# Moving the split of the last-layer weight and the second pair's x parts between the opening windows, with a second set of chunk buffers and a new step order for the closing window

A Trainium2 kernel in Tile, reviewed for correctness before it was run.

## The reference

~~~python
import numpy as np
import jax
import jax.numpy as jnp
def _softmax(x, axis=-1):
    return jax.nn.softmax(x, axis=axis)
def _gelu(x):
    return jax.nn.gelu(x, approximate=True)
def _silu(x):
    return jax.nn.silu(x)
def _sigmoid(x):
    return jax.nn.sigmoid(x)
def _layernorm(x, axis=-1, eps=1e-5):
    m = jnp.mean(x, axis=axis, keepdims=True)
    v = jnp.var(x, axis=axis, keepdims=True)
    return (x - m) / jnp.sqrt(v + eps)
def _scatter_add(tgt, idx, src, axis=0):
    return tgt.at[idx].add(src)
def _segment_sum(src, seg, n):
    return jax.ops.segment_sum(src, seg, n)
kernel_name = 'mk_adj_resnorm_d2_adj_512_afa544'
def setup_inputs(seed: int = 0):
    np.random.seed(seed)
    _w = jnp.asarray
    def _rec_inputs():
        import jax
        import jax.numpy as jnp
        _gk = jax.random.key(seed)
        x = -0.0002928 + 1 * jax.random.normal(jax.random.fold_in(_gk, 1), (64, 256, 512), jnp.float32)
        _a = jax.random.bernoulli(jax.random.fold_in(_gk, 2), 0.125, (256, 256))
        _af = _a.astype(jnp.float32)
        adj = _af
        return x, adj
    x, adj = _rec_inputs()
    def _L0_gnn_setup():
        import jax, jax.numpy as jnp
        import numpy as np
        B, N, D, H = (4, 2048, 512, 8)
        HD = D // H
        key = jax.random.key(seed)
        ks = jax.random.split(key, 10)
        x = jax.random.normal(ks[0], (B, N, D), dtype=jnp.float32)
        adj = (jax.random.uniform(ks[1], (N, N)) < 0.1).astype(jnp.float32)
        s = 1.0 / np.sqrt(D)
        Wq = jax.random.normal(ks[2], (D, D), dtype=jnp.float32) * s
        Wk = jax.random.normal(ks[3], (D, D), dtype=jnp.float32) * s
        Wv = jax.random.normal(ks[4], (D, D), dtype=jnp.float32) * s
        Wo = jax.random.normal(ks[5], (D, D), dtype=jnp.float32) * s
        bq = jnp.zeros((D,), jnp.float32)
        bk = jnp.zeros((D,), jnp.float32)
        bv = jnp.zeros((D,), jnp.float32)
        bo = jnp.zeros((D,), jnp.float32)
        return {'x': x, 'adj': adj, 'Wq': Wq, 'bq': bq, 'Wk': Wk, 'bk': bk, 'Wv': Wv, 'bv': bv, 'Wo': Wo, 'bo': bo}
    _L0_gnn_all = _L0_gnn_setup()
    _L0_gnn_in = {k: v for k, v in _L0_gnn_all.items() if k in ('Wq', 'bq', 'Wk', 'bk', 'Wv', 'bv', 'Wo', 'bo', )}
    del _L0_gnn_all
    def _L1_gnn_setup():
        import jax, jax.numpy as jnp
        import numpy as np
        B, N, D, O = (8, 4096, 512, 512)
        key = jax.random.key(seed)
        k1, k2, k3, k4 = jax.random.split(key, 4)
        x = jax.random.normal(k1, (B, N, D), dtype=jnp.float32)
        adj = jax.random.uniform(k2, (N, N), dtype=jnp.float32)
        weight = jax.random.normal(k3, (D, O), dtype=jnp.float32) * 0.02
        bias = jax.random.normal(k4, (O,), dtype=jnp.float32) * 0.02
        return {'x': x, 'adj': adj, 'weight': weight, 'bias': bias}
    _L1_gnn_all = _L1_gnn_setup()
    _L1_gnn_in = {k: v for k, v in _L1_gnn_all.items() if k in ('weight', 'bias', )}
    del _L1_gnn_all
    return {
        "x": x,
        "adj": adj,
        "L0_gnn_Wq": _L0_gnn_in["Wq"],
        "L0_gnn_bq": _L0_gnn_in["bq"],
        "L0_gnn_Wk": _L0_gnn_in["Wk"],
        "L0_gnn_bk": _L0_gnn_in["bk"],
        "L0_gnn_Wv": _L0_gnn_in["Wv"],
        "L0_gnn_bv": _L0_gnn_in["bv"],
        "L0_gnn_Wo": _L0_gnn_in["Wo"],
        "L0_gnn_bo": _L0_gnn_in["bo"],
        "L1_gnn_weight": _L1_gnn_in["weight"],
        "L1_gnn_bias": _L1_gnn_in["bias"],
    }
def reference(x, adj, L0_gnn_Wq, L0_gnn_bq, L0_gnn_Wk, L0_gnn_bk, L0_gnn_Wv, L0_gnn_bv, L0_gnn_Wo, L0_gnn_bo, L1_gnn_weight, L1_gnn_bias):
    import jax
    import jax.numpy as jnp
    def _L0_gnn_ref(x, adj, Wq, bq, Wk, bk, Wv, bv, Wo, bo):
        import jax, jax.numpy as jnp
        import numpy as np
        B, N, D, H = (4, 2048, 512, 8)
        HD = D // H
        b, n, d = x.shape
        q = (x @ Wq + bq).reshape(b, n, H, HD)
        k = (x @ Wk + bk).reshape(b, n, H, HD)
        v = (x @ Wv + bv).reshape(b, n, H, HD)
        scores = jnp.einsum('bqhd,bkhd->bhqk', q, k) / jnp.sqrt(jnp.float32(HD))
        scores = scores + (1.0 - adj)[None, None, :, :] * -1000000000.0
        attn = jax.nn.softmax(scores, axis=-1)
        out = jnp.einsum('bhqk,bkhd->bqhd', attn, v).reshape(b, n, d)
        return out @ Wo + bo
    def _L1_gnn_ref(x, adj, weight, bias):
        import jax, jax.numpy as jnp
        import numpy as np
        B, N, D, O = (8, 4096, 512, 512)
        y = jnp.einsum('nm,bmd->bnd', adj, x)
        out = jnp.einsum('bnd,do->bno', y, weight) + bias
        return out
    x = _layernorm(x + _L0_gnn_ref(x, adj, L0_gnn_Wq, L0_gnn_bq, L0_gnn_Wk, L0_gnn_bk, L0_gnn_Wv, L0_gnn_bv, L0_gnn_Wo, L0_gnn_bo), axis=-1)
    x = _layernorm(x + _L1_gnn_ref(x, adj, L1_gnn_weight, L1_gnn_bias), axis=-1)
    return x
~~~

## The kernel before

This version passed the check below.

~~~python
import math
from contextlib import ExitStack
import concourse.bass as bass
import concourse.tile as tile
from concourse import mybir
from concourse.masks import make_identity
F32 = mybir.dt.float32
F32R = mybir.dt.float32r
I32 = mybir.dt.int32
AF = mybir.ActivationFunctionType
OP = mybir.AluOpType
AX = mybir.AxisListType
P = 128
H = 8
EPS = 1e-5
FINE = 4096.0
MASKED = -1000000000.0
RANGE = 1e15
def tile_adj_resnorm(tc, x, adj, wq, bq, wk, bk, wv, bv, wo, bo, w1, b1, out):
    good = fast(tc, x, adj, wq, bq, wk, bk, wv, bv, wo, bo, w1, b1, out)
    with tc.If(good < P):
        general(tc, x, adj, wq, bq, wk, bk, wv, bv, wo, bo, w1, b1, out)
def fast(tc, x, adj, wq, bq, wk, bk, wv, bv, wo, bo, w1, b1, out):
    nc = tc.nc
    B, N, D = x.shape
    HD = D // H
    DC = D // P
    NC = N // P
    NP = B // 2
    HF = D // 2
    assert B % 2 == 0 and B > 2 and D == 512 and N == 256 and HD == 64
    qscale = 1.0 / math.sqrt(HD)
    xc = x.rearrange("(t b) (c p) d -> t b c p d", b=2, p=P)
    xb = x.rearrange("(t b) (m i) (d q j) -> t d q i (b m) j", b=2, i=32, d=DC, q=4)
    xr = x.rearrange("(t b) (c p) d -> t p b c d", b=2, p=P)
    outr = out.rearrange("(t b) (c p) d -> t b p c d", b=2, p=P)
    ctx = ExitStack()
    pool = lambda name, bufs, **kw: ctx.enter_context(tc.tile_pool(name=name, bufs=bufs, **kw))
    cpool = pool("consts", 1)
    xpool = pool("xp", 1)
    stage = pool("stage", 4)
    parts = pool("parts", 4)
    chunks = pool("chunks", 3)
    differences = pool("differences", 4)
    wring = pool("wr", 6)
    scratch = pool("scratch", 1, space=bass.MemoryType.DRAM)
    rpool = pool("rp", 2)
    one = pool("one", 1)
    qk = pool("qk", 3)
    four = pool("four", 4)
    small = pool("small", 2)
    ps_at = pool("ps_at", 4, space=bass.MemoryType.PSUM)
    ps_mm = pool("ps_mm", 4, space=bass.MemoryType.PSUM)
    XC, R, XF, XG, XL, XD, Q, K, V, E, SM, O, HL, Y, ST, CP, CUT = ({} for _ in range(17))
    def load_x(p, i):
        if p < NP:
            t = XC[p, i] = stage.tile([P, D], F32, name="x")
            for q in range(4):
                nc.sync.dma_start(t[q * 32:(q + 1) * 32].rearrange("i (m j) -> i m j", j=32), xb[p, i, q])
    def load_r(p):
        if p < NP:
            t = rpool.tile([P, 2, NC, D], F32, name="r")
            nc.sync.dma_start(t, xr[p])
            R[p] = [t[:, b] for b in range(2)]
    ones = cpool.tile([P, 32], F32, name="ones")
    nc.gpsimd.memset(ones, 1.0)
    for i in range(4):
        t = XC[0, i] = four.tile([P, D], F32, name="v")
        nc.sync.dma_start(t, xc[0, i // 2, i % 2])
    ident = one.tile([P, P], F32, name="zc")
    make_identity(nc, ident)
    def by_partition(b, name):
        t = cpool.tile([P, DC], F32, name=name)
        nc.sync.dma_start(t, b.rearrange("(c p) -> p c", p=P))
        return t
    def on_all(b, name):
        t = cpool.tile([P, D], F32, name=name)
        nc.sync.dma_start(t, b.partition_broadcast(P))
        return t
    SOURCE = dict(v=wv, q=wq, k=wk, o=wo, l=w1)
    WP, SCRATCH, RAW = {}, {}, {}
    STREAM = [(name, p, i) for w in range(1, NP - 1) for name, p in
              (("o", w - 1), ("v", w + 1), ("q", w + 1), ("k", w + 1),
               *([("l", w - 1)] if w < NP - 2 else [("o", w), ("l", w - 1)])) for i in range(3)]
    def load_w(n=1):
        for _ in range(n):
            if STREAM:
                name, p, i = STREAM.pop(0)
                t = wring.tile([P, DC, D], F32R, name="wr")
                nc.gpsimd.dma_start(t, SCRATCH[name, i])
                WP[name, p, i] = t
    def raw_weight(name, tiles, queue):
        for i in range(3):
            SCRATCH[name, i] = scratch.tile([P, DC, D], F32, name=f"{name}{i}")
        n = DC // len(tiles)
        for i, t in enumerate(tiles):
            for k in range(n):
                RAW[name, i * n + k] = t[:, k]
            w = SOURCE[name][i * n * P:(i + 1) * n * P]
            if name == "o":
                for a in range(n):
                    queue.dma_start(t[:, a], w.rearrange("(h a i) e -> a h i e", h=4, a=2)[a])
            else:
                queue.dma_start(t, w.rearrange("(c p) e -> p c e", p=P))
    def split_w(name, k):
        high, low, diff = (parts.tile([P, D], F32R, name=n) for n in ("high", "low", "diff"))
        cut = one.tile([P, D], F32, name="cut")
        cut_low(RAW[name, k], cut, low)
        difference(RAW[name, k], low, diff)
        nc.scalar.activation(high, cut, AF.Copy)
        nc.scalar.activation(low, low.bitcast(F32), AF.Copy, scale=FINE)
        nc.scalar.activation(diff, diff.bitcast(F32), AF.Copy, scale=-1 / FINE)
        for i, part in enumerate((high, low, diff)):
            nc.sync.dma_start(SCRATCH[name, i][:, k], part.bitcast(F32))
    LOADS = [(1 + n // 4, n % 4) for n in range(4 * NP - 4)]
    def load_next():
        if LOADS:
            load_x(*LOADS.pop(0))
    def cut_low(a, cut, low):
        nc.vector.tensor_scalar(cut.bitcast(I32), a.bitcast(I32), -int(FINE), None, op0=OP.bitwise_and)
        nc.vector.tensor_tensor(low, a, cut, op=OP.subtract)
    def difference(a, low, diff):
        nc.vector.scalar_tensor_tensor(diff, low.bitcast(F32), -(FINE + 1), a, op0=OP.mult, op1=OP.add)
    raw_weight("v", [four.tile([P, 2, D], F32, name="o") for _ in range(2)], nc.scalar)
    nc.scalar.activation(small.tile([P, 1], F32, name="table"), ones[:, 0:1], AF.Exp)
    whole = lambda: [rpool.tile([P, DC, D], F32, name="r")]
    raw_weight("q", whole(), nc.sync)
    bq_s, bk_s = by_partition(bq, "bq"), by_partition(bk, "bk")
    raw_weight("k", whole(), nc.sync)
    adj_s = one.tile([P, NC, N], F32, name="sm")
    nc.sync.dma_start(adj_s, adj.rearrange("(c p) m -> p c m", p=P))
    for _ in range(4):
        load_next()
    bv_s = cpool.tile([P, DC], F32, name="bv")
    for d in range(DC):
        nc.sync.dma_start(bv_s[:, d:d + 1], bv.rearrange("(g h a i u) -> g a h i u", h=4, a=2, i=32, u=1)[d // 2, d % 2])
    bo_s, b1_s = on_all(bo, "bo"), on_all(b1, "b1")
    power = cpool.tile([P, 4], F32, name="power")
    nc.gpsimd.memset(power, -0.5)
    adjT = cpool.tile([P, NC, N], F32R, name="adjT")
    mask = adjT.bitcast(F32)
    acc = cpool.tile([P, N // 32], F32, name="acc")
    def adj_t():
        pt = ps_mm.tile([P, NC, N], F32, name="mm")
        for mc in range(NC):
            for c in range(NC):
                nc.tensor.transpose(pt[:, mc, c * P:(c + 1) * P], adj_s[:, c, mc * P:(mc + 1) * P], ident)
        nc.vector.tensor_copy(adjT, pt)
        square = one.tile([P, NC, N], F32, name="vc")
        nc.vector.tensor_tensor(square, adj_s, adj_s, op=OP.mult)
        nc.vector.tensor_tensor(square, square, adj_s, op=OP.not_equal)
        nc.vector.memset(acc, 0.0)
        nc.vector.tensor_reduce(acc[:, 0:1], square, AX.XY, OP.max)
        nc.vector.tensor_scalar(acc, acc, RANGE * RANGE, None, op0=OP.mult)
    def bv_wo():
        wide = one.tile([P, DC, P], F32, name="vc")
        nc.vector.tensor_copy(wide, bv_s[:, :, None].to_broadcast([P, DC, P]))
        pm = ps_mm.tile([P, D], F32, name="mm")
        for d in range(DC):
            nc.tensor.matmul(pm, wide[:, d, :], RAW["o", d], start=d == 0, stop=d == DC - 1)
        nc.vector.tensor_tensor(bo_s, bo_s, pm, op=OP.add)
    due = []
    def later(n, f, *args):
        due.append([n, f, args])
    def tick():
        for d in due:
            d[0] -= 1
        ready = [d for d in due if d[0] <= 0]
        due[:] = [d for d in due if d[0] > 0]
        for _, f, args in ready:
            f(*args)
    BANKS = {}
    def x_t(p, i):
        xs = XC.pop((p, i))
        if p == 0:
            pt = ps_mm.tile([P, DC, P], F32, name="mm")
            if i == 0:
                for d in range(DC):
                    if d % 2 == 0:
                        t = qk.tile([P, 2, D], F32, name="kT")
                    XF[p, d] = t[:, d % 2]
            for d in range(DC):
                nc.tensor.transpose(pt[:, d, :], xs[:, d * P:(d + 1) * P], ident)
            for d in range(DC):
                to = XF[p, d][:, i * P:(i + 1) * P]
                if d % 2:
                    nc.scalar.activation(to, pt[:, d], AF.Copy)
                else:
                    nc.vector.tensor_copy(to, pt[:, d])
        else:
            if p > 1:
                XF[p, i] = xpool.tile([P, D], F32, name="xT")
                XC[p, i] = xs
            elif i % 2 == 0:
                t = four.tile([P, 2, D], F32, name="o")
                XF[p, i], XF[p, i + 1] = t[:, 0], t[:, 1]
            nc.vector.transpose(XF[p, i], xs)
            if p == 1:
                load_next()
    def x_parts(p, k):
        XG[p, k], XL[p, k] = (parts.tile([P, D], F32R, name=n) for n in ("high", "low"))
        cut_low(XF[p, k], XC[p, k], XL[p, k])
        later(1, x_high, p, k)
    def x_diff(p, k):
        XD[p, k] = parts.tile([P, D], F32R, name="diff")
        difference(XF.pop((p, k)), XL[p, k], XD[p, k])
    def x_high(p, k):
        nc.scalar.activation(XG[p, k], XC.pop((p, k)), AF.Copy)
        load_next()
    def chunk_parts(name, p, j):
        a = (O if name == "o" else Y)[p, j // 2][:, j % 2].rearrange("p k i -> p (k i)")
        cut = one.tile([P, D], F32, name="cut")
        high, low = (chunks.tile([P, D], F32R, name=n) for n in ("chigh", "clow"))
        diff = differences.tile([P, D], F32R, name="cdiff")
        cut_low(a, cut, low)
        difference(a, low, diff)
        CP[name, p, j] = high, low, diff
        CUT[name, p, j] = cut
        later(1, chunk_high, name, p, j)
    def chunk_high(*chunk):
        if chunk in CUT:
            nc.scalar.activation(CP[chunk][0], CUT.pop(chunk), AF.Copy)
    def operands(name, p, j, i, k):
        if (name, p, i) in WP:
            w = WP[name, p, i][:, k]
            rows = CP[name, p, j][i][:, k * P:(k + 1) * P] if name in "ol" else (XG, XL, XD)[i][p, k]
        else:
            w, rows = RAW[name, k], XF[p, k]
        if name in "vqk":
            return (rows[:, j * P:(j + 1) * P], w) if name == "v" else (w[:, j * P:(j + 1) * P], rows)
        return rows, w
    def part_product(pm, name, p, j, i):
        begins = (name, p, 1) in WP
        for k in range(DC):
            nc.tensor.matmul(pm, *operands(name, p, j, i, k), start=k == 0 and i == begins, stop=k == DC - 1,
                             skip_group_check=True)
    def near(name, p, j):
        chunk_high(name, p, j)
        pm = BANKS[name, p, j] = ps_mm.tile([P, D], F32, name="mm")
        if (name, p, 1) in WP:
            part_product(pm, name, p, j, 1)
        part_product(pm, name, p, j, 0)
        if (name, p, 1) in WP:
            nc.scalar.activation(pm, pm, AF.Copy, scale=1 + 1 / FINE)
    def far(name, p, j):
        pm = BANKS.pop((name, p, j))
        if (name, p, 2) in WP:
            part_product(pm, name, p, j, 2)
        b, c = divmod(j, 2)
        if name in "ol":
            r = R[p][b][:, c]
            if p < NP - 2:
                if j == 0:
                    ST[p, name] = small.tile([P, 4], F32, name="sums")
                nc.vector.scalar_tensor_tensor(r, pm, 1.0, r, op0=OP.mult, op1=OP.add, accum_out=ST[p, name][:, j:j + 1])
                if j == 3:
                    norm(p, name)
            else:
                nc.vector.tensor_tensor(r, r, pm, op=OP.add)
                norm_tile(p, name, j)
        elif name == "v":
            if c == 0:
                V[p, b] = four.tile([P, NC, D], F32, name="v")
            nc.scalar.activation(V[p, b][:, c], pm, AF.Copy)
        else:
            T, bias = (K, bk_s) if name == "k" else (Q, bq_s)
            if c == 0:
                T[p, b] = qk.tile([P, 2, 2, N], F32, name=name + "T")
            nc.scalar.activation(T[p, b][:, c].rearrange("p b i -> p (b i)"), pm, AF.Identity, bias=bias[:, j:j + 1])
    UNITS = [(g, b) for g in range(2) for b in range(2)]
    def scores(p, u):
        g, b = UNITS[u]
        for kc in range(NC):
            sc = [ps_at.tile([P, 2, N], F32, name="at") for s in range(2)]
            for a in range(2):
                for s in range(2):
                    r = slice(s * HD, (s + 1) * HD)
                    nc.tensor.matmul(sc[s][:, a, :], K[p, g][r, a, b, kc * P:(kc + 1) * P], Q[p, g][r, a, b, :],
                                     start=True, stop=True)
            e = E[p, u, kc] = one.tile([P, 2, 2, N], F32, name=f"e{kc}")
            for s in range(2):
                nc.scalar.activation(e[:, s], sc[s], AF.Exp, scale=qscale)
            later(1 + kc, masked, p, u, kc)
    def masked(p, u, kc):
        e = E[p, u, kc].rearrange("p s a n -> p (s a) n")
        nc.vector.tensor_tensor(e, e, mask[:, kc:kc + 1, :].to_broadcast([P, 4, N]), op=OP.mult)
        if kc:
            later(1, summed, p, u)
    def summed(p, u):
        sm = SM[p, u] = one.tile([P, 2, 2, N], F32, name="sm")
        nc.vector.tensor_tensor(sm, E[p, u, 0], E[p, u, 1], op=OP.add)
    def values(p, u):
        g, b = UNITS[u]
        if g == 0:
            O[p, b] = four.tile([P, NC, DC, P], F32, name="o")
        while (p, u) not in SM:
            tick()
        e = [E.pop((p, u, kc)) for kc in range(NC)]
        sm = SM.pop((p, u))
        at = ps_at.tile([P, 2, N], F32, name="at")
        for h in range(4):
            nc.tensor.matmul(at[h * 32:(h + 1) * 32, 0, :], ones, sm[:, h % 2, h // 2, :], start=True, stop=True)
        zc = one.tile([P, N], F32, name="zc")
        nc.scalar.activation(zc, at[:, 0, :], AF.Copy)
        at = ps_at.tile([P, 2, N], F32, name="at")
        for a in range(2):
            for kc in range(NC):
                for h in range(4):
                    col = g * HF + h * HD + a * 32
                    nc.tensor.matmul(at[h * 32:(h + 1) * 32, a, :], V[p, b][:, kc, col:col + 32],
                                     e[kc][:, h % 2, h // 2, :], start=kc == 0, stop=kc == NC - 1)
        vc = one.tile([P, 2, N], F32, name="vc")
        nc.scalar.activation(vc, at, AF.Copy)
        divided(p, u, vc, zc)
    def divided(p, u, vc, zc):
        g, b = UNITS[u]
        z = one.tile([P, N], F32, name="z")
        nc.vector.transpose(z, zc)
        z1 = z.rearrange("p (j k) -> p j k", k=32)[:, :, 0]
        rz = small.tile([P, N // 32], F32, name="rz")
        nc.vector.reciprocal(rz, z1)
        rs = one.tile([P, N], F32, name="zc")
        nc.vector.transpose(rs, rz[:, :, None].to_broadcast([P, N // 32, 32]))
        nc.vector.tensor_tensor(O[p, b][:, :, 2 * g:2 * g + 2].rearrange("p c a i -> p a c i"),
                                vc.rearrange("p a (c i) -> p a c i", c=NC),
                                rs.rearrange("p (c i) -> p c i", c=NC)[:, None].to_broadcast([P, 2, NC, P]), op=OP.mult)
        seen = small.tile([P, N // 32], F32, name="seen")
        nc.gpsimd.tensor_tensor(seen, rz, z1, op=OP.add)
        nc.gpsimd.tensor_tensor(acc, acc, seen, op=OP.add)
    def biased(p, b, bias):
        nc.vector.tensor_tensor(R[p][b], R[p][b], bias[:, None, :].to_broadcast([P, NC, D]), op=OP.add)
    def with_bo(p, b):
        biased(p, b, bo_s)
    def norm(p, name):
        mean = small.tile([P, 4], F32, name="mean")
        nc.vector.tensor_scalar(mean, ST.pop((p, name)), -1 / D, None, op0=OP.mult)
        squares = small.tile([P, 4], F32, name="squares")
        for j in range(4):
            later(1 + j // 2, squared, p, j, mean, squares)
        later(2, inverse_roots, p, name, mean, squares)
    def squared(p, j, mean, squares):
        waste = one.tile([P, D], mybir.dt.bfloat16, name="z")
        nc.scalar.activation(waste, R[p][j // 2][:, j % 2], AF.Square, bias=mean[:, j:j + 1], accum_out=squares[:, j:j + 1])
    def inverse_roots(p, name, mean, squares):
        nc.vector.tensor_scalar(squares, squares, 1 / D, EPS, op0=OP.mult, op1=OP.add)
        rstd = small.tile([P, 4], F32, name="rstd")
        nc.gpsimd.tensor_tensor(rstd, squares, power, op=OP.pow)
        later(1, less_of, p, name, 0, mean, rstd)
    def norm_tile(p, name, j):
        st = small.tile([P, nc.vector.BN_STATS_DIM], F32, name="st")
        nc.vector.bn_stats(st, R[p][j // 2][:, j % 2])
        mv = small.tile([P, nc.vector.BN_AGGR_DIM], F32, name="mv")
        nc.vector.bn_aggr(mv, st)
        ve = small.tile([P, 1], F32, name="ve")
        nc.vector.tensor_scalar(ve, mv[:, 1:2], EPS, None, op0=OP.add)
        rstd = small.tile([P, 1], F32, name="rstd1")
        nc.gpsimd.tensor_tensor(rstd, ve, power[:, 0:1], op=OP.pow)
        mean = small.tile([P, 1], F32, name="mean1")
        nc.vector.tensor_scalar(mean, mv[:, 0:1], -1.0, None, op0=OP.mult)
        later(1, less_of, p, name, j, mean, rstd)
    def less_of(p, name, j, mean, rstd):
        n = rstd.shape[1]
        less = small.tile([P, n], F32, name=f"less{n}")
        nc.vector.tensor_tensor(less, mean, rstd, op=OP.mult)
        for i in range(n):
            later(1 + i // 2, normed, p, name == "l", j + i, rstd[:, i:i + 1], less[:, i:i + 1])
    def normed(p, layer, j, rstd, less):
        b, c = divmod(j, 2)
        r = R[p][b][:, c]
        nc.scalar.activation(r, r, AF.Identity, scale=rstd, bias=less)
        if layer and p >= NP - 2:
            nc.sync.dma_start(outr[p, b, :, c], r)
        elif layer and c:
            nc.sync.dma_start(outr[p, b], R[p][b])
        if layer and j == 3:
            R.pop(p)
            if p + 2 < NP - 1:
                load_r(p + 2)
        if layer == 0 and c and (b == 0 or p >= NP - 2):
            for half in range(2):
                later(1 + half, halves, p, b, half)
    def halves(p, b, half):
        if p < NP - 2 or b == 0:
            hl = one.tile([P, 2, NC, HF], F32R, name=f"hl{half}")
        else:
            hl = qk.tile([P, 2, NC, HF], F32R, name=("qT", "kT")[half])
        HL[p, b, half] = hl
        r = R[p][b][:, :, half * HF:(half + 1) * HF]
        nc.scalar.activation(hl[:, 0], r, AF.Copy)
        nc.vector.tensor_tensor(hl[:, 1], r, hl[:, 0].bitcast(F32), op=OP.subtract)
    def adj_x(p, i):
        b, half = divmod(i, 2)
        if half == 0:
            Y[p, b] = four.tile([P, NC, DC, P], F32, name="o")
        while (p, b, half) not in HL:
            tick()
        hl = HL.pop((p, b, half))
        pm = ps_mm.tile([P, 2, N], F32, name="mm")
        for j in range(2):
            for mc in range(NC):
                for i in range(2):
                    nc.tensor.matmul(pm[:, j, :], hl[:, i, mc, j * P:(j + 1) * P], adjT[:, mc, :],
                                     start=mc == 0 and i == 0, stop=mc == NC - 1 and i == 1)
        nc.scalar.activation(Y[p, b][:, :, 2 * half:2 * half + 2].rearrange("p c j i -> p j c i"), pm.rearrange("p j (c i) -> p j c i", c=NC), AF.Copy)
        if half:
            later(1, biased, p, b, b1_s)
        if p < NP - 2 and b == 0:
            later(1, halves, p, 1, half)
    LAGGED = []
    def caught_up(n=0):
        while len(LAGGED) > n:
            name, p, j = LAGGED.pop(0)
            far(name, p, j)
            if j == 3 and (name, p, 2) in WP:
                load_w()
    def block(name, p, j):
        near(name, p, j)
        if j == 3 and (name, p, 0) in WP:
            load_w(2)
        LAGGED.append((name, p, j))
        caught_up(2 if (name, p, 0) in WP else 0)
    def between(w):
        ahead, behind = w + 1, w - 1
        b = lambda name: [(block, name, behind if name in "ol" else ahead, j) for j in range(4)]
        v, q, k, o, l = (b(n) for n in "vqkol")
        c = lambda name, p: [(chunk_parts, name, p, j) for j in range(4)]
        y = [(adj_x, behind, i) for i in range(4)]
        bo_steps = [(with_bo, w, b) for b in range(2)]
        x_steps = [(x_t, w + 2, i) for i in range(4) if w + 2 < NP]
        x1 = [[s for f in (x_t, x_parts) for s in [(f, w + 2, i)] if w + 2 < NP] for i in range(4)]
        x2 = [[(x_diff, w + 2, i)] if w + 2 < NP else [] for i in range(4)]
        slot, f1 = [None], [(caught_up, 1)]
        f0 = [(caught_up,)]
        split = lambda name: [(split_w, name, i) for i in range(4)]
        mixed = lambda m, n: [s for pair in zip(m, n) for s in pair]
        halves_tiles = lambda: [one.tile([P, 2, D], F32, name=f"hl{i}") for i in range(2)]
        if w == -1:
            return [(x_t, 0, i) for i in range(4)] + mixed(v, split("v")) + mixed(q, split("q")) + [(adj_t,)] + \
                mixed(k, x_steps)
        if w == 0:
            raw_weight("o", halves_tiles(), nc.sync)
            PENDING[:] = [s for m, n in zip(x1, x2) for s in m + n]
            return slot + mixed(v, split("k")) + slot + q[:3] + split("o") + [(bv_wo,), (load_w, 3)] + \
                [(lambda: raw_weight("l", halves_tiles(), nc.sync),)] + slot + q[3:] + k[:2] + split("l") + \
                [(load_r, 0)] + slot + k[2:] + bo_steps + c("o", w)[:2] + \
                [(load_w, 3), (load_r, 1)]
        co, cl = c("o", behind), c("l", behind)
        seq = slot + co[2:3] + o[:1] + f1 + co[3:] + o[1:2] + PENDING[:6] + o[2:] + PENDING[6:] + f1 + slot + f0 + v + q[:1] + slot + q[1:2] + f1 + \
            y[:1] + f0 + y[1:2] + q[2:3] + (cl[:2] if w < NP - 2 else []) + y[2:3] + f0 + y[3:] + q[3:] + \
            (cl[2:3] if w < NP - 2 else []) + k[:1] + bo_steps + slot + k[1:2]
        PENDING[:] = x1[3] + x2[3]
        if w == NP - 2:
            co = c("o", w)
            return seq + k[2:3] + co[:1] + k[3:] + co[1:2] + [(block, "o", w, 0)] + cl[:1] + [(block, "o", w, 1)] + cl[1:2]
        seq += k[2:] + x1[0] + l[:1] + f1 + x2[0] + x1[1] + x2[1] + l[1:2] + cl[3:] + \
            l[2:3] + c("o", w)[:1] + x1[2] + x2[2] + l[3:] + f1 + c("o", w)[1:2]
        return seq
    PENDING = []
    def slot(before, unit):
        if before[0] >= 0:
            values(*before)
        scores(*unit)
    def steps(seq, units):
        for step in seq:
            if step is None:
                before = units.pop(0)
                step = slot, before, units[0]
            f, *args = step
            f(*args)
            if f in (block, slot, adj_x, values, split_w):
                tick()
    def window(w):
        steps(between(w), [(w - 1, 3)] + [(w, u) for u in range(4)])
    def last_window():
        p, q = NP - 2, NP - 1
        for name, r in (("o", p), ("l", p - 1)):
            for i in range(3):
                for to in range(r + 1, NP):
                    WP[name, to, i] = WP[name, r, i]
        def rows_of_q():
            R[q] = [four.tile([P, NC, D], F32, name="v") for b in range(2)]
            for b in range(2):
                nc.sync.dma_start(R[q][b], xr[q][:, b])
        pairs = {"r": p - 1, "p": p, "q": q}
        def some(what):
            for word in what.split():
                if word == "slot":
                    yield None
                elif word == "f":
                    yield (caught_up,)
                elif word[0] == "y":
                    yield from ((caught_up,), *((adj_x, pairs[word[1]], 2 * int(word[2]) + i) for i in range(2)))
                else:
                    yield chunk_parts if word[0] == "c" else block, word[-3], pairs[word[-2]], int(word[-1])
        bo_steps = [(with_bo, q, b) for b in range(2)]
        seq = [None, (rows_of_q,), *some("lr0 cop2 lr1 cop3 op2 clr2 op3 clr3 f slot yp0 lr2 yp1"), *bo_steps,
               *some("slot coq0 lr3 coq1 oq0 clp0 oq1 clp1 f slot lp0 clp2 lp1 clp3 yq0"), (values, q, 3),
               *some("lp2 coq2 lp3 coq3 oq2 clq0 oq3 f clq1 lq0 lq1 yq1 clq2 clq3 lq2 lq3 f")]
        steps(seq, [(p, 3), (q, 0), (q, 2), (q, 1), (q, 3)])
        while due:
            tick()
    with tc.manual_schedule(engines={mybir.EngineType.PE, mybir.EngineType.DVE}):
        window(-1)
    with tc.manual_schedule(engines={mybir.EngineType.PE}):
        window(0)
    with tc.manual_schedule(engines={mybir.EngineType.PE, mybir.EngineType.Activation, mybir.EngineType.DVE}):
        for w in range(1, NP - 1):
            window(w)
    with tc.manual_schedule(engines={mybir.EngineType.PE}):
        last_window()
    good = one.tile([P, N // 32], F32, name="good")
    nc.vector.tensor_scalar(good, acc, RANGE, None, op0=OP.is_le)
    least = one.tile([P, 1], F32, name="least")
    nc.vector.tensor_reduce(least, good, AX.X, OP.min)
    count = ps_mm.tile([P, 1], F32, name="mm")
    nc.tensor.matmul(count[0:32], ones, least, start=True, stop=True)
    n_good = one.tile([1, 1], mybir.dt.int32, name="n_good")
    nc.vector.tensor_copy(n_good, count[0:1])
    got = nc.values_load(n_good[0:1, 0:1], min_val=0, max_val=P,
                         skip_runtime_bounds_check_because="it counts partitions")
    ctx.close()
    return got
def general(tc, x, adj, wq, bq, wk, bk, wv, bv, wo, bo, w1, b1, out):
    nc = tc.nc
    B, N, D = x.shape
    DC, NC, G, HG = D // P, N // P, 2, H // 2
    xr = x.rearrange("b (c p) d -> b p c d", p=P)
    outr = out.rearrange("b (c p) d -> b p c d", p=P)
    with ExitStack() as ctx:
        cpool = ctx.enter_context(tc.tile_pool(name="g_consts", bufs=1))
        work = ctx.enter_context(tc.tile_pool(name="g_work", bufs=1))
        small = ctx.enter_context(tc.tile_pool(name="g_small", bufs=2))
        ps_sc = ctx.enter_context(tc.tile_pool(name="g_sc", bufs=1, space=bass.MemoryType.PSUM))
        ps_mm = ctx.enter_context(tc.tile_pool(name="g_mm", bufs=2, space=bass.MemoryType.PSUM))
        ident = cpool.tile([P, P], F32, name="g_ident")
        make_identity(nc, ident)
        def weights(w, name):
            t = cpool.tile([P, DC, D], F32, name=name)
            nc.sync.dma_start(t, w.rearrange("(c p) e -> p c e", p=P))
            return t
        def on_all(b, name):
            t = cpool.tile([P, D], F32, name=name)
            nc.sync.dma_start(t, b.partition_broadcast(P))
            return t
        def by_partition(b, name):
            t = cpool.tile([P, DC], F32, name=name)
            nc.sync.dma_start(t, b.rearrange("(c p) -> p c", p=P))
            return t
        wq_s, wk_s, wv_s = weights(wq, "g_wq"), weights(wk, "g_wk"), weights(wv, "g_wv")
        wo_s, w1_s = weights(wo, "g_wo"), weights(w1, "g_w1")
        bq_s, bk_s = by_partition(bq, "g_bq"), by_partition(bk, "g_bk")
        bv_s, bo_s, b1_s = on_all(bv, "g_bv"), on_all(bo, "g_bo"), on_all(b1, "g_b1")
        adj_s = cpool.tile([P, NC, N], F32, name="g_adj")
        nc.sync.dma_start(adj_s, adj.rearrange("(c p) m -> p c m", p=P))
        mask = cpool.tile([P, NC, N], F32, name="g_mask")
        nc.vector.tensor_scalar(mask, adj_s, -1.0, 1.0, op0=OP.mult, op1=OP.add)
        nc.vector.tensor_scalar(mask, mask, MASKED, None, op0=OP.mult)
        adjT = cpool.tile([P, NC, N], F32, name="g_adjT")
        pt = ps_mm.tile([P, NC, N], F32, name="g_mm")
        for mc in range(NC):
            for c in range(NC):
                nc.tensor.transpose(pt[:, mc, c * P:(c + 1) * P], adj_s[:, c, mc * P:(mc + 1) * P], ident)
        nc.vector.tensor_copy(adjT, pt)
        power = cpool.tile([P, 1], F32, name="g_power")
        nc.gpsimd.memset(power, -0.5)
        def flipped(to, rows, c):
            pt = ps_mm.tile([P, DC, P], F32, name="g_mm")
            for d in range(DC):
                nc.tensor.transpose(pt[:, d, :], rows[:, c, d * P:(d + 1) * P], ident)
            nc.vector.tensor_copy(to[:, :, c * P:(c + 1) * P], pt)
        def product(left, right, n):
            pm = ps_mm.tile([P, n], F32, name="g_mm")
            for d in range(DC):
                nc.tensor.matmul(pm, left(d), right(d), start=d == 0, stop=d == DC - 1)
            return pm
        def layer_norm(y, res, pm):
            nc.vector.tensor_tensor(y, pm, res, op=OP.add)
            st = small.tile([P, nc.vector.BN_STATS_DIM], F32, name="g_st")
            nc.vector.bn_stats(st, y)
            mv = small.tile([P, nc.vector.BN_AGGR_DIM], F32, name="g_mv")
            nc.vector.bn_aggr(mv, st)
            ve = small.tile([P, 1], F32, name="g_ve")
            nc.vector.tensor_scalar(ve, mv[:, 1:2], EPS, None, op0=OP.add)
            rstd = small.tile([P, 1], F32, name="g_rstd")
            nc.gpsimd.tensor_tensor(rstd, ve, power, op=OP.pow)
            nc.vector.tensor_scalar(y, y, mv[:, 0:1], rstd, op0=OP.subtract, op1=OP.mult)
        with tc.For_i(0, B, 1) as i:
            X = work.tile([P, NC, D], F32, name="g_x")
            nc.sync.dma_start(X, xr[bass.ds(i, 1)].rearrange("o p c d -> p (o c) d"))
            XT = work.tile([P, DC, N], F32, name="g_xT")
            for c in range(NC):
                flipped(XT, X, c)
            QT = work.tile([P, DC, N], F32, name="g_qT")
            KT = work.tile([P, DC, N], F32, name="g_kT")
            for w, b, to in ((wq_s, bq_s, QT), (wk_s, bk_s, KT)):
                for c in range(DC):
                    pm = product(lambda d: w[:, d, c * P:(c + 1) * P], lambda d: XT[:, d, :], N)
                    nc.vector.tensor_scalar(to[:, c, :], pm, b[:, c:c + 1], None, op0=OP.add)
            nc.vector.tensor_scalar(QT, QT, 1.0 / math.sqrt(D // H), None, op0=OP.mult)
            V = work.tile([P, NC, D], F32, name="g_v")
            for c in range(NC):
                pm = product(lambda d: XT[:, d, c * P:(c + 1) * P], lambda d: wv_s[:, d, :], D)
                nc.vector.tensor_tensor(V[:, c, :], pm, bv_s, op=OP.add)
                nc.vector.tensor_tensor(X[:, c, :], X[:, c, :], bo_s, op=OP.add)
            O = work.tile([P, NC, D], F32, name="g_o")
            for c in range(NC):
                for g in range(G):
                    sc = ps_sc.tile([P, 2, HG // 2, N], F32, name="g_sc")
                    for a in range(HG // 2):
                        for s in range(2):
                            r = slice(s * 64, (s + 1) * 64)
                            nc.tensor.matmul(sc[:, s, a, :], QT[r, g * 2 + a, c * P:(c + 1) * P],
                                             KT[r, g * 2 + a, :], start=True, stop=True)
                    e = work.tile([P, HG, N], F32, name="g_e")
                    nc.vector.tensor_tensor(e, sc.rearrange("p s a n -> p (s a) n"),
                                            mask[:, c:c + 1, :].to_broadcast([P, HG, N]), op=OP.add)
                    top = small.tile([P, HG], F32, name="g_top")
                    nc.vector.tensor_reduce(top, e, AX.X, OP.max, negate=True)
                    total = small.tile([P, HG], F32, name="g_total")
                    for j in range(HG):
                        nc.scalar.activation(e[:, j, :], e[:, j, :], AF.Exp, bias=top[:, j:j + 1],
                                             accum_out=total[:, j:j + 1])
                    rs = small.tile([P, HG], F32, name="g_rs")
                    nc.vector.reciprocal(rs, total)
                    eT = work.tile([P, NC, HG, P], F32, name="g_eT")
                    for kc in range(NC):
                        pt = ps_mm.tile([P, HG, P], F32, name="g_mm")
                        for j in range(HG):
                            nc.tensor.transpose(pt[:, j, :], e[:, j, kc * P:(kc + 1) * P], ident)
                        nc.vector.tensor_copy(eT[:, kc], pt)
                    pv = ps_mm.tile([P, HG, 64], F32, name="g_mm")
                    for j in range(HG):
                        h = g * HG + 2 * (j % 2) + j // 2
                        for kc in range(NC):
                            nc.tensor.matmul(pv[:, j, :], eT[:, kc, j, :], V[:, kc, h * 64:(h + 1) * 64],
                                             start=kc == 0, stop=kc == NC - 1)
                    for j in range(HG):
                        h = g * HG + 2 * (j % 2) + j // 2
                        nc.vector.tensor_scalar(O[:, c, h * 64:(h + 1) * 64], pv[:, j, :], rs[:, j:j + 1], None,
                                                op0=OP.mult)
            for c in range(NC):
                flipped(XT, O, c)
            for c in range(NC):
                pm = product(lambda d: XT[:, d, c * P:(c + 1) * P], lambda d: wo_s[:, d, :], D)
                layer_norm(X[:, c, :], X[:, c, :], pm)
            for d in range(DC):
                pm = ps_mm.tile([P, N], F32, name="g_mm")
                for mc in range(NC):
                    nc.tensor.matmul(pm, X[:, mc, d * P:(d + 1) * P], adjT[:, mc, :], start=mc == 0,
                                     stop=mc == NC - 1)
                nc.vector.tensor_copy(QT[:, d, :], pm)
            for c in range(NC):
                nc.vector.tensor_tensor(X[:, c, :], X[:, c, :], b1_s, op=OP.add)
                pm = product(lambda d: QT[:, d, c * P:(c + 1) * P], lambda d: w1_s[:, d, :], D)
                layer_norm(V[:, c, :], X[:, c, :], pm)
            nc.sync.dma_start(outr[bass.ds(i, 1)].rearrange("o p c d -> p (o c) d"), V)
_INS = ['x', 'adj', 'L0_gnn_Wq', 'L0_gnn_bq', 'L0_gnn_Wk', 'L0_gnn_bk', 'L0_gnn_Wv', 'L0_gnn_bv',
        'L0_gnn_Wo', 'L0_gnn_bo', 'L1_gnn_weight', 'L1_gnn_bias']
_OUTS = [((64, 256, 512), 'float32')]
def kernel(**inputs):
    import numpy as _np
    import concourse.bacc as _bacc
    import concourse.tile as _tile
    from concourse import mybir as _mybir
    from concourse.bass_utils import run_bass_kernel_spmd as _run
    nc = _bacc.Bacc("TRN2", target_bir_lowering=False, num_devices=1)
    arrays, args = {}, []
    for name in _INS:
        a = _np.ascontiguousarray(inputs[name])
        arrays[f"in_{name}_dram"] = a
        args.append(nc.dram_tensor(f"in_{name}_dram", a.shape, _mybir.dt.from_np(a.dtype), kind="ExternalInput").ap())
    for i, (shape, dtype) in enumerate(_OUTS):
        dt = _mybir.dt.from_np(_np.dtype(dtype))
        args.append(nc.dram_tensor(f"out_{i}_dram", shape, dt, kind="ExternalOutput").ap())
    with _tile.TileContext(nc) as tc:
        tile_adj_resnorm(tc, *args)
    r = _run(nc, [arrays], core_ids=[0])
    got = tuple(r.results[0][f"out_{i}_dram"] for i in range(len(_OUTS)))
    return got[0]
~~~

## The change

The change evens out work between the first two windows. The parts of x pair 2 are cut in window 0, and the three-way split of the last weight moves to window 1, interleaved with the V product and using the chunk buffers. At the end, where no x parts are needed any more, the freed `high`/`low`/`diff` buffers serve every second chunk. Chunks in the closing window can then be prepared two at a time, well ahead of the products that read them.

~~~diff
--- before.py
+++ after.py
@@ -102,9 +102,13 @@
                     queue.dma_start(t[:, a], w.rearrange("(h a i) e -> a h i e", h=4, a=2)[a])
             else:
                 queue.dma_start(t, w.rearrange("(c p) e -> p c e", p=P))
     def split_w(name, k):
-        high, low, diff = (parts.tile([P, D], F32R, name=n) for n in ("high", "low", "diff"))
+        if name == "l":
+            high, low = (chunks.tile([P, D], F32R, name=n) for n in ("chigh", "clow"))
+            diff = differences.tile([P, D], F32R, name="cdiff")
+        else:
+            high, low, diff = (parts.tile([P, D], F32R, name=n) for n in ("high", "low", "diff"))
         cut = one.tile([P, D], F32, name="cut")
         cut_low(RAW[name, k], cut, low)
         difference(RAW[name, k], low, diff)
         nc.scalar.activation(high, cut, AF.Copy)
@@ -169,8 +173,10 @@
         due[:] = [d for d in due if d[0] > 0]
         for _, f, args in ready:
             f(*args)
     BANKS = {}
+    DEEP = [("l", NP - 3, 1), ("l", NP - 3, 3)] + [(n, p, j) for n in "ol" for p in (NP - 2, NP - 1) for j in (1, 3)]
+    DEEP.remove(("o", NP - 2, 1))
     def x_t(p, i):
         xs = XC.pop((p, i))
         if p == 0:
             pt = ps_mm.tile([P, DC, P], F32, name="mm")
@@ -209,10 +215,13 @@
         load_next()
     def chunk_parts(name, p, j):
         a = (O if name == "o" else Y)[p, j // 2][:, j % 2].rearrange("p k i -> p (k i)")
         cut = one.tile([P, D], F32, name="cut")
-        high, low = (chunks.tile([P, D], F32R, name=n) for n in ("chigh", "clow"))
-        diff = differences.tile([P, D], F32R, name="cdiff")
+        if (name, p, j) in DEEP:
+            high, low, diff = (parts.tile([P, D], F32R, name=n) for n in ("high", "low", "diff"))
+        else:
+            high, low = (chunks.tile([P, D], F32R, name=n) for n in ("chigh", "clow"))
+            diff = differences.tile([P, D], F32R, name="cdiff")
         cut_low(a, cut, low)
         difference(a, low, diff)
         CP[name, p, j] = high, low, diff
         CUT[name, p, j] = cut
@@ -438,15 +447,14 @@
             return [(x_t, 0, i) for i in range(4)] + mixed(v, split("v")) + mixed(q, split("q")) + [(adj_t,)] + \
                 mixed(k, x_steps)
         if w == 0:
             raw_weight("o", halves_tiles(), nc.sync)
-            PENDING[:] = [s for m, n in zip(x1, x2) for s in m + n]
+            x_all = [s for m, n in zip(x1, x2) for s in m + n]
             return slot + mixed(v, split("k")) + slot + q[:3] + split("o") + [(bv_wo,), (load_w, 3)] + \
-                [(lambda: raw_weight("l", halves_tiles(), nc.sync),)] + slot + q[3:] + k[:2] + split("l") + \
-                [(load_r, 0)] + slot + k[2:] + bo_steps + c("o", w)[:2] + \
-                [(load_w, 3), (load_r, 1)]
+                [(lambda: raw_weight("l", halves_tiles(), nc.sync),)] + slot + q[3:] + k[:2] + x_all[:6] + \
+                [(load_r, 0)] + slot + k[2:] + x_all[6:] + bo_steps + c("o", w)[:2] + [(load_w, 3), (load_r, 1)]
         co, cl = c("o", behind), c("l", behind)
-        seq = slot + co[2:3] + o[:1] + f1 + co[3:] + o[1:2] + PENDING[:6] + o[2:] + PENDING[6:] + f1 + slot + f0 + v + q[:1] + slot + q[1:2] + f1 + \
+        seq = slot + co[2:3] + o[:1] + f1 + co[3:] + o[1:2] + PENDING[:6] + o[2:] + PENDING[6:] + f1 + slot + f0 + (mixed(v, split("l")) if w == 1 else v) + q[:1] + slot + q[1:2] + f1 + \
             y[:1] + f0 + y[1:2] + q[2:3] + (cl[:2] if w < NP - 2 else []) + y[2:3] + f0 + y[3:] + q[3:] + \
             (cl[2:3] if w < NP - 2 else []) + k[:1] + bo_steps + slot + k[1:2]
         PENDING[:] = x1[3] + x2[3]
         if w == NP - 2:
@@ -466,9 +474,9 @@
                 before = units.pop(0)
                 step = slot, before, units[0]
             f, *args = step
             f(*args)
-            if f in (block, slot, adj_x, values, split_w):
+            if f in (block, slot, adj_x, values):
                 tick()
     def window(w):
         steps(between(w), [(w - 1, 3)] + [(w, u) for u in range(4)])
     def last_window():
@@ -492,11 +500,11 @@
                     yield from ((caught_up,), *((adj_x, pairs[word[1]], 2 * int(word[2]) + i) for i in range(2)))
                 else:
                     yield chunk_parts if word[0] == "c" else block, word[-3], pairs[word[-2]], int(word[-1])
         bo_steps = [(with_bo, q, b) for b in range(2)]
-        seq = [None, (rows_of_q,), *some("lr0 cop2 lr1 cop3 op2 clr2 op3 clr3 f slot yp0 lr2 yp1"), *bo_steps,
-               *some("slot coq0 lr3 coq1 oq0 clp0 oq1 clp1 f slot lp0 clp2 lp1 clp3 yq0"), (values, q, 3),
-               *some("lp2 coq2 lp3 coq3 oq2 clq0 oq3 f clq1 lq0 lq1 yq1 clq2 clq3 lq2 lq3 f")]
+        seq = [None, (rows_of_q,), *some("cop2 cop3 lr0 clr2 lr1 clr3 op2 op3 f slot yp0 lr2 yp1"), *bo_steps,
+               *some("slot coq0 coq1 lr3 clp0 clp1 oq0 oq1 f clp2 clp3 slot lp0 lp1 yq0"), (values, q, 3),
+               *some("coq2 coq3 lp2 lp3 clq0 clq1 oq2 oq3 f lq0 lq1 yq1 clq2 clq3 lq2 lq3 f")]
         steps(seq, [(p, 3), (q, 0), (q, 2), (q, 1), (q, 3)])
         while due:
             tick()
     with tc.manual_schedule(engines={mybir.EngineType.PE, mybir.EngineType.DVE}):
~~~

## The check

The check is the build for the chip, then a run in the instruction-level simulator with its race detector on. The run must end, and the outputs must be finite and agree with the reference within bounds. The ways it can end:

A. it passes
B. a data race: two accesses to the same memory (SBUF, PSUM or DRAM) that nothing orders, a PSUM bank conflict among them
C. a semaphore race: a wait that different increments can meet, or an increment or clear that is not ordered with a wait and can change what the wait sees
D. deadlock or hang: instructions wait on each other for ever, whether the build finds the cycle, the simulator stops, or the run times out
E. NaN or inf turns up in an output or on the way
F. wrong values: finite, but they differ from the reference by more than the check allows
G. a read of memory that was never written or still holds another tile's data, or an access out of bounds
H. the build refuses the kernel: no space, an operand or instruction that the hardware rules do not allow, or a check of the builder such as low-precision accumulation
I. the chip stops the program with an error

## The review, before the run

The arithmetic is unchanged, and the pools, tags and tile shapes stay as they were, so space is not at issue. The risk lies in slot rotation against the fixed engine orders. A claim should come after the last use of the tile `bufs` claims back; where it does not, its wait must close no cycle through the fixed engines.

**Raw `l` weight in `hl0`/`hl1` (least trust).** These tiles must be read by all four `split_w("l", k)` before `halves(0, 0, 0)` claims `hl0`, because window 1 fixes PE, ACT and DVE order.
- After the four `o` blocks LAGGED is [o2, o3]. `f1` retires o2, and `f0` runs `far("o", 0, 3)`, which calls `norm`.
- The tick after v0 runs squares 0 and 1. The tick after v1 runs squares 2 and 3 and `inverse_roots`. v2's tick runs `less_of`, and v3's runs `normed` 0 and 1.
- `halves` first fires at q0's tick. The order is v3, tick, split 3, q0, tick, so split 3 comes first.
- This holds only because `split_w` left the tick list. With its ticks, `halves` would land before splits 2 and 3.

**Removed ticks elsewhere.** In window -1 `due` is empty. In window 0, `masked` and `summed` still complete within slot, v0 and v1. `values` also ticks until SM exists.

**Chunk slots in window 1.** `chigh`/`clow` (3) run o0, o1, o2, o3, s0..s3, l0. s0 to s2 take the slots of o1 to o3, whose `near` is done before v. s3 waits only for s0's DMA. `cdiff` (4): s0..s3 take o0..o3, whose `far` is done at `f0`. `cut` is free after o3's `chunk_high` at o1's tick.

**Scratch `l`.** Its writes precede the first `l` load, which q3's `load_w(2)` issues. The DRAM tile orders the two.

**x parts of pair 2.** They follow split `o`, whose slots free on its store DMAs. `xT` (1) turns over after each `x_diff`. `x_high(2,2)` and `x_high(2,3)` fall to window 1's first tick, before v needs them. PENDING is empty in window 1, so nothing runs twice. `load_next` still issues pair 3 before `x_t(3, 0)`.

**First DEEP chunk, (l,29,1) in window 30.** It takes x31,0's slots. Block (o,30,0) retires k2 and block (o,30,1) retires k3, so even `diff` is free. `DEEP.remove(("o", NP - 2, 1))` is needed, since that chunk is cut while k3's `far` is still open.

**Closing window, `parts` (4).** The order is l29,1; o30,3; l29,3; o31,1; l30,1; l30,3; o31,3; l31,1; l31,3. l30,1 follows `far` of l29,1 at `op3`. l30,3 follows the first `f`. o31,3 follows l29,3, retired at `oq1`. l31,1 follows o31,1, retired at the second `f`. l31,3 follows l30,1, retired at `yq0`.

**Closing window, `chunks` and `cdiff`.** l29,2 takes o30,0's `cdiff`, retired inside `lr0`, one step earlier. l30,2 takes `chigh` from l29,2 (`lr2`), and o31,2 takes it from o31,0 (`oq0`). The rest also have more than one step of room.

**Adjacent chunk steps.** `cop2 cop3` share the single `cut`. The second waits for a `chunk_high` traced later, but only PE order is fixed there. Window 0 already ended with such a pair.

**`four` tag `o`.** Y[30,1] takes O[30,1], read by `cop2`/`cop3`. O[31,1] takes Y[29,1], read by `clr2`/`clr3`. Y[31,0] takes O[31,0], read by `coq0`/`coq1`. All readers come earlier.

**PSUM.** At most three product banks of four are open, and `far` is FIFO.

**Data order.** `coq0` follows `values(31, 2)` and `coq2` follows `values(31, 3)`. `clp2` follows `yp1` and `clq0` follows `yq0`. Every j of l29, o30, o31, l30 and l31 appears once and in order. `biased` precedes each last `far`.

**Numerics.** Parts have the same dtype, scales and order in `CP`, and the same sums.

Chances: A 0.88, B 0.01, C 0.01, D 0.05, E 0.005, F 0.015, G 0.01, H 0.015, I 0.005.

Forecast: A

## The result

The version passed the check.

## An earlier try

An earlier version of this change deadlocked:

~~~text
DeadlockException: Deadlock detected!
Tile x_1617 (needed by I-1618, InstDMACopy from kernel.py::59) is waiting for a slot of tag 'x' (without tag= or offset=, a tile's tag is its name) of pool 'stage' (bufs=4); all of that tag's slots are held by x_847, x_853, x_973, x_979.
Tile r_1986 (needed by I-1987, InstDMACopy from kernel.py::63) is waiting for a slot of tag 'r' (without tag= or offset=, a tile's tag is its name) of pool 'rp' (bufs=2); all of that tag's slots are held by r_790, r_913.
Tile wr_1352 (needed by I-1353, InstDMACopy from kernel.py::90) is waiting for a slot of tag 'wr' (without tag= or offset=, a tile's tag is its name) of pool 'wr' (bufs=6); all of that tag's slots are held by wr_1052, wr_1054, wr_1130, wr_1243, wr_1245, wr_911.
Tile hl1_1230 (needed by I-1231, InstActivation from kernel.py::398) is waiting for a slot of tag 'hl1' (without tag= or offset=, a tile's tag is its name) of pool 'one' (bufs=1); all of that tag's slots are held by hl1_690.
[cut]
~~~

From that version to this one:

~~~diff
--- before.py
+++ after.py
@@ -475,7 +475,7 @@
                 step = slot, before, units[0]
             f, *args = step
             f(*args)
-            if f in (block, slot, adj_x, values, split_w):
+            if f in (block, slot, adj_x, values):
                 tick()
     def window(w):
         steps(between(w), [(w - 1, 3)] + [(w, u) for u in range(4)])
~~~

## Which parts matter

Each of these was run through the same check:

- the change without its part at lines 106 to 106 (from `high, low, diff = (parts.tile([P, D], F32R, name=n) for n in ("high", `) of the kernel before: deadlocked ("DeadlockException: Deadlock detected! / Tile x_1617 (needed by I-1618, InstDMACopy from kernel.py::59) is waiting for a slot of tag 'x' (without tag= or offset=, a tile's tag is its name) of pool 'stage' (bufs=4); all of that tag's slots are held by x_847, x_853, x_973, x_979. / Tile r_1986 (needed by I-1987, InstDMACopy from kernel.py::63) is waiting for a slot of tag 'r' (without tag= or offset=, a tile's tag is its name) of pool 'rp' (bufs=2); all of that tag's slots are held by r_790, r_913.")
- the change without its part at lines 213 to 214 (from `high, low = (chunks.tile([P, D], F32R, name=n) for n in ("chigh", "clo`) of the kernel before: passed the check

## Why

Two runs decide the risky places. Both concern the split of the last weight, which moved from window 0 to window 1.

**Raw weight in `hl0` and `hl1`.** `raw_weight("l", halves_tiles(), nc.sync)` puts k = 0, 1 in `hl0` and k = 2, 3 in `hl1`, each a tag with one slot. `split_w("l", 0)` and `split_w("l", 1)` are the last readers of `hl0`; splits 2 and 3 are the last readers of `hl1`. The next owners are the `halves` calls for pair 0.

The ticks set when those calls are traced. `f0` runs `far("o", 0, 3)`, which calls `norm`. Counting ticks from there:
- Ticks 1 and 2 run the squares and `inverse_roots`.
- Tick 3 runs `less_of`.
- Tick 4 runs `normed` for j = 0, 1.
- Tick 5 runs `halves(0, 0, 0)` and tick 6 runs `halves(0, 0, 1)`.

In this version only the v blocks tick during `mixed(v, split("l"))`. Four ticks have passed when split 3 is traced. `hl0` is claimed at q0's tick and `hl1` one tick later, both after every split.

The earlier try differed only in `if f in (block, slot, adj_x, values, split_w):`. There split 2's own tick was the sixth. In code order the claim of `hl1` by `halves(0, 0, 1)` then stands before split 3, which still has to read the old `hl1`. PE, Activation and DVE run in code order in window 1. The `Copy` in `halves` waits for the slot on Activation. The subtract in `halves` waits for that `Copy` on DVE, and split 3's `cut_low` stands behind the subtract. The message agrees: `hl1_1230 (needed by I-1231, InstActivation from kernel.py::398)` waits while `hl1_690` holds the slot. The claims of `hl1` are, in code order, raw `o`, raw `l` and then the `halves` tiles. `hl1_690` precedes `r_790`, the tile of `load_r(0)`, so it is a raw tile, and the one just before the first `halves` claim is the raw `l` tile. The waits on `x`, `r` and `wr` are read here as consequences.

**Buffers of the split.** The parts of x pair 2 are now cut in window 0, so from window 1's first tick on they fill all four slots of `high`, `low` and `diff`. Their readers are the v, q and k products of window 1. `if name == "l":` sends the split to `chunks` and `differences` instead. Without that part the build deadlocked. Split 0 stands after v0, and its claim of `low` would stand before the k blocks that last read the x parts. DVE and Activation would stop there, and the product banks would no longer be emptied. The lines shown from that run name only `x` and `r`, so this chain is read from the code.

In the chunk buffers the splits fit. `cdiff` has four slots, held by o0 to o3, and `f0` traces the last `far` before split 0. For `chigh` and `clow`, splits 0 to 2 follow the `near` of o1 to o3, and split 3 needs only split 0's store. Placing the splits before `f0` would have put the last `cdiff` claim in front of o3's `far` (not run).

**Scratch.** The first load of `l` is issued by q3's `load_w(2)`, after all four splits. Splits traced after that load would leave it reading unwritten scratch (not run).

**Closing window.** The second set of buffers was not needed to pass the check: without the `DEEP` branch in `chunk_parts` the kernel also passed. The adjacent pairs such as `cop2 cop3` share one `cut`. The second of a pair waits for a `chunk_high` traced later on Activation, and that wait closes no cycle here. Only PE is fixed in the closing window, but `cl[:2]` is such a pair in windows 1 to `NP - 3`, where Activation and DVE are fixed too, and it passed.

**Not settled.** No run tests `DEEP.remove(("o", NP - 2, 1))`, the new closing order on its own, or the move of the x parts on its own.

## On a chip

The pass shows neither whether the new order is faster nor how it behaves on a chip; nothing shown bears on speed. The split weight goes out on the sync queue and is read back on the gpsimd queue, and the Trainium skill's page "DMA: Bandwidth & Descriptors" states that only a wait on the first transfer's full semaphore orders such a pair. That this wait is in place rests on the race detector's pass.

## The review in hindsight

The forecast was right. The deciding step was counting ticks from `f0` and seeing that the claim holds "only because `split_w` left the tick list"; the earlier try, which differs in that line alone, deadlocked.

Two details were loose. The review asked for all four reads before `halves(0, 0, 0)` claims `hl0`, and said that with ticks "`halves` would land before splits 2 and 3". That is true of `halves(0, 0, 0)`, but it is not what deadlocks: `hl0` needs only splits 0 and 1, which `n = DC // len(tiles)` and `RAW[name, i * n + k] = t[:, k]` show. The fatal claim is that of `hl1` at the sixth tick, before split 3 alone.

The review also called `DEEP.remove(("o", NP - 2, 1))` "needed". It did not follow the case through: `near` reads only the low and high parts, and k3's `far` comes after it on PE, so a waiting `diff` need not close a cycle. No run tests it.

The `if name == "l"` branch proved essential. The review checked that the chunk slots suffice but did not say that the `parts` slots would have failed.

## What to carry to other kernels

When work is moved between phases of a software-pipelined kernel, recount every deferred call, because a step that advances the deferral counter can also move the next claim of a single-slot buffer. Check whether the last reader of the old tile stands before that claim in code order; where it does not, trace whether the wait closes a cycle through the engines whose schedule is fixed. When work that claims a set of buffers moves earlier, check who claims the same set next; here the weight split changed pools, and leaving that out deadlocked. Among the tiles a deadlock message lists, look for the waiter that stands in code order before the holder's last reader.
